# A change to a kernel

A Trainium2 kernel in raw Bass for eight cores. Each change is traced through the code before it is run; then its result is given, and at the end why.

## The inputs

The reference program's inputs, by name, type and shape, before any split over the cores:

~~~text
x: float32 [16, 256, 128]
ctx_512: float32 [16, 1601, 64]
g_xattn: float32 [1]
g_ffn: float32 [1]
L0_xattn_Wk: float32 [128, 128]
L0_xattn_bk: float32 [128]
L0_xattn_Wq: float32 [128, 128]
L0_xattn_bq: float32 [128]
L0_xattn_Wv: float32 [128, 128]
L0_xattn_bv: float32 [128]
L0_xattn_Wck: float32 [64, 128]
L0_xattn_bck: float32 [128]
L0_xattn_Wcq: float32 [128, 128]
L0_xattn_bcq: float32 [128]
L0_xattn_Wcv: float32 [64, 128]
L0_xattn_bcv: float32 [128]
L0_xattn_Wp: float32 [128, 128]
L0_xattn_bp: float32 [128]
L0_ffn_rw1: float32 [128, 512]
L0_ffn_rb1: float32 [512]
L0_ffn_rw2: float32 [512, 8]
L0_ffn_rb2: float32 [8]
L0_ffn_w1: float32 [8, 128, 512]
L0_ffn_b1: float32 [8, 512]
L0_ffn_w2: float32 [8, 512, 128]
L0_ffn_b2: float32 [8, 128]
~~~

## The kernel

This version passes the check below. Parts that the changes do not touch are left out, as marked.

~~~python
from contextlib import ExitStack
import concourse.bass as bass
from concourse import mybir
from concourse.alu_op_type import AluOpType as ALU
F32 = mybir.dt.float32
F32R = mybir.dt.float32r
BF16 = mybir.dt.bfloat16
U32 = mybir.dt.uint32
ACT = mybir.ActivationFunctionType
AX_X = mybir.AxisListType.X
CORES = 8
P = 128
T = 256
C = 128
H = 16
D = C // H
GROUP = 4
GROUPS = H // GROUP
HEAD_ROWS = 4 * D
SHIFT, SHIFT_STEP = 3, 16
VW = D + 1
PAIR = 2
EPS = 1e-5
NEG = -1.0e37
DMA = 16
LEAD = 3
EARLY = 9
WARM_UP = 24
CROSS, SELF = 0, 1
def join_stats(nc, dve, stats, joined, mean, var_eps, joined_1, joined_2, eps_done, count):
    nc.vector.tensor_tensor(joined[:, :, 0:2], stats[:, :, 1:3], stats[:, :, 4:6], ALU.add)
    nc.vector.tensor_tensor(joined[:, :, 2], stats[:, :, 1], stats[:, :, 4], ALU.subtract).then_inc(joined_1, 1)
    dve.wait_ge(joined_1, count)
    nc.vector.tensor_scalar(mean, joined[:, :, 0], 0.5, None, ALU.mult)
    nc.vector.tensor_scalar(joined[:, :, 3], joined[:, :, 1], 1.0 / C, EPS, ALU.mult, ALU.add)
    nc.vector.scalar_tensor_tensor(joined[:, :, 4], joined[:, :, 2], 0.25, joined[:, :, 2], ALU.mult,
                                   ALU.mult).then_inc(joined_2, 1)
    dve.wait_ge(joined_2, count)
    nc.vector.tensor_tensor(var_eps, joined[:, :, 3], joined[:, :, 4], ALU.add).then_inc(eps_done, 1)
def layer(nc, x, ctx_t, w, k_rows, gate_rows, out):
    B = x.shape[0]
    CK, TC = ctx_t.shape[1:]
    NCH = -(-TC // P)
    TAIL = TC - (NCH - 1) * P
    KEYS = T + TC
    KW = T + NCH * P
    STEPS = (NCH - 1) // PAIR + 2
    assert (NCH - 1) % PAIR == 0
    NG = B * GROUPS
    ALL = NG * STEPS
    QUARTERS = 4
    QW = TC // QUARTERS
    LAST_W = TC - (QUARTERS - 1) * QW
    LAST_W += LAST_W % 2
    assert QW % 2 == 0 and LAST_W <= 512
    SCALE = float(D) ** -0.5
    BANKS = 3
    SUB = B * T // P
    E, HID = w["ffn_w"].shape[0], w["rw1"].shape[1]
    M, NE = HID // P, E + 1
    HALVED = 2
    WIDE_FROM = GROUP * (ALL - 10)
    SMALL_BANK = BANKS + 1
    def score_bank(number):
        if number >= WIDE_FROM:
            return (number - WIDE_FROM) % (BANKS + 1)
        s, k = divmod(number, GROUP)
        if k < BANKS:
            return k
        done, d = divmod(s - 1, STEPS)
        small = d in (1, STEPS - LEAD) or (done, d) in ((GROUPS, 2), (GROUPS, 3), (GROUPS + 1, 3), (GROUPS + 1, 4))
        return 0 if small else SMALL_BANK
    def bank_before(number):
        before = number - 1
        while score_bank(before) != score_bank(number):
            before -= 1
        return before
    def hidden_no(e, m, b):
        return b * HALVED * M + e * M + m if e < HALVED else B * HALVED * M + (e - HALVED) * M + m
    def parts_no(e, m, b):
        return b * M + m if e == 1 else B * M + (e - HALVED) * M + m
    UNITS = [("cross", qt, i, kc) for i in range(GROUP) for qt in range(2) for kc in range(QUARTERS)]
    UNITS += [("self", qt, i, 0) for qt in range(2) for i in (0, 2)]
    NU = len(UNITS)
    HEAD_UNITS = 2 * QUARTERS
    UNITS_AHEAD = [5, 3, 4, 5, 4, 5, 5, 5]
    assert len(UNITS_AHEAD) == STEPS and sum(UNITS_AHEAD) == NU
    QSLOTS = 3
    def ahead(s):
        n, pos = divmod(s + LEAD, STEPS)
        if n == 0:
            first, last = (EARLY + (NU - EARLY) * t // (STEPS - LEAD) for t in (s, s + 1))
        else:
            first, last = sum(UNITS_AHEAD[:pos]), sum(UNITS_AHEAD[:pos + 1])
        return n + 1, list(range(first, last))
    with ExitStack() as ctx:
        def sb(name, shape, dt=F32):
            return ctx.enter_context(nc.sbuf_tensor(name, shape, dt))
        def psum(name, shape):
            return ctx.enter_context(nc.psum_tensor(name, shape, F32))
        def sem(name):
            return ctx.enter_context(nc.semaphore(name))
# ... lines 103 to 112 left out
        up_hi, up_lo = sb("up_hi", [P, NE, HID], F32R), sb("up_lo", [P, NE, HID], F32R)
        down_hi, down_lo = sb("down_hi", [P, E, M, C], F32R), sb("down_lo", [P, E, M, C], F32R)
        fb = sb("fb", [P, w["fb"].shape[1]])
        up_b = fb[:, 0:NE * M].rearrange("p (e m) -> p e m", m=M)
        rw2_sb = fb[:, NE * M:NE * M + M * E].rearrange("p (m e) -> p m e", e=E)
        rb2_row, ffn_gate_in = fb[:, NE * M + M * E:NE * M + M * E + E], fb[:, NE * M + M * E + E:NE * M + M * E + E + 1]
        b2_cols = fb[:, NE * M + M * E + E + 1:NE * M + M * E + E + 1 + E]
        ffn_gate, expert_no = sb("ffn_gate", [P, 1]), sb("expert_no", [P, E])
        x_in, xn, xn_t = sb("x_in", [P, SUB, C]), sb("xn", [P, SUB, C]), sb("xn_t", [P, B * T])
# ... lines 122 to 124 left out
        LAST_ROWS = slice(CK - 1, P)
# ... lines 126 to 129 left out
        KEY_PARTS, QUERY_PARTS = (0, 0, 1), (0, 1, 0)
# ... lines 131 to 144 left out
        ps_y = psum("ps_y", [P, 2, T])
        ps_m = psum("ps_m", [P, 512])
        k_flat = k_parts[:, :, :].rearrange("p a n -> p (a n)")
        kx_flat = kx[:, :, :].rearrange("p g n -> p (g n)")
        q_flat = [t[:, :, :, :].rearrange("p i s n -> p (i s n)") for t in q]
        v_flat = [t[:, :, :, :].rearrange("p c h d -> p (c h d)") for t in v]
        probs_flat = probs[:, :, :, :].rearrange("p a i n -> p (a i n)")
        q_parts_flat = q_parts[:, :, :, :, :].rearrange("p b a s n -> p (b a s n)")
        later_k = probs_flat[:, 0:2 * KEYS].rearrange("p (a n) -> p a n", a=2)
        later_q = xn[:, 0:2, :].rearrange("p t c -> p (t c)")
        TR, HW = B * T, M * B * T
        def carve(flat, *widths):
            edges = [sum(widths[:k]) for k in range(len(widths) + 1)]
            assert edges[-1] <= flat.shape[1]
            return [flat[:, a:b] for a, b in zip(edges, edges[1:])]
        def by_m(flat):
            return flat.rearrange("p (m t) -> p m t", t=TR)
        assert (NG - 1) % QSLOTS == 1
        hid_router, acc, rows_n, y = carve(k_flat, HW, TR, TR, TR)
        hid = [by_m(hid_router), by_m(probs_flat[:, 0:HW])]
        hid_hi = [by_m(q_flat[n][:, 0:HW]) for n in (0, 2)]
        x_hi, x_lo = carve(q_parts_flat, TR, TR)
        hid_lo_0, hid_lo_1 = carve(kx_flat[:, 0:(GROUPS - 1) * KW], HW, HW)
        hid_lo = [by_m(hid_lo_0), by_m(hid_lo_1)]
        weighed, gates_t = carve(v_flat[0], 2 * TR, TR)
        weighed, gates_t = weighed.rearrange("p (a n) -> p a n", n=TR), gates_t[0:E, :]
        spread = [t.rearrange("p (e n) -> p e n", n=TR) for t in
                  carve(q_flat[(NG - 1) % QSLOTS].bitcast(F32), 2 * TR, 2 * TR) + carve(probs_flat[:, HW:2 * HW], 2 * TR, 2 * TR)]
        rows_n, y = (t.rearrange("p (t c) -> p t c", c=C) for t in (rows_n, y))
        logits, best, best_at, best_no, diff, half_tanh, prob, pick, gates = carve(
            xn_t[:, :], SUB * E, SUB * 8, SUB * 8, SUB * 2, SUB, SUB, 2 * SUB, 2 * SUB * E, SUB * E)
        logits, best, best_at, best_no, gates = (
            t.rearrange("p (t e) -> p t e", t=SUB) for t in (logits, best, best_at.bitcast(U32), best_no, gates))
        prob = prob.rearrange("p (k t) -> p k t", k=2)
        pick = pick.rearrange("p (k t e) -> p k t e", k=2, t=SUB)
        RING_H, RING_O = BANKS, BANKS + 1
        ps_h, ps_o = ps_a, ps_s
        ps_t = ps_y[:, :, :].rearrange("p s t -> p (s t)")
        out_banks = [ps_o[:, n, :] for n in range(BANKS)] + [ps_m[:, :]]
        last_banks = [ps_o[:, 0, :], ps_o[:, 1, :]]
        score_banks = [ps_s[:, n, :] for n in range(BANKS)] + [ps_a[:, 0, :], ps_m[:, :]]
        wc_in, wa_in, wb_in, x_loaded = sem("wc_in"), sem("wa_in"), sem("wb_in"), sem("x_loaded")
        ctx_loaded = [sem(f"ctx{b}_loaded") for b in range(B)]
        idents_zero, idents_set, mask_set = sem("idents_zero"), sem("idents_set"), sem("mask_set")
        half_set, head_mask_set, ones_set, pads_set, v_ones_set = (
            sem("half_set"), sem("head_mask_set"), sem("ones_set"), sem("pads_set"), sem("v_ones_set"))
        y_zeroed, rows_zeroed = sem("y_zeroed"), sem("rows_zeroed")
        gate_set, bp_gated_set, x_plus_set = sem("gate_set"), sem("bp_gated_set"), sem("x_plus_set")
        stats_done, joined_1, joined_2, eps_done = sem("stats_done"), sem("joined_1"), sem("joined_2"), sem("eps_done")
        rstd_done, xn_done, xnt_ps, xnt_done = sem("rstd_done"), sem("xn_done"), sem("xnt_ps"), sem("xnt_done")
        qk_ps, qk_hi, qk_lo = sem("qk_ps"), sem("qk_hi"), sem("qk_lo")
        cq_ps, cq_hi, cq_lo = sem("cq_ps"), sem("cq_hi"), sem("cq_lo")
        ck_ps, ck_hi, ck_lo = sem("ck_ps"), sem("ck_hi"), sem("ck_lo")
        cv_ps, cv_done, v_ps, v_done = sem("cv_ps"), sem("cv_done"), sem("v_ps"), sem("v_done")
        kx_in = [sem(f"kx{g}_in") for g in range(GROUPS)]
        q_rows_zeroed, shift_zeroed = sem("q_rows_zeroed"), sem("shift_zeroed")
        cross_rows_in, own_rows_in, rows_in = sem("cross_rows_in"), sem("own_rows_in"), sem("rows_in")
        first_spread, spread_done = sem("first_spread"), sem("spread_done")
        later_hi, later_lo, later_k_stored = sem("later_hi"), sem("later_lo"), sem("later_k_stored")
        first_own_in = sem("first_own_in")
        unit_ready, unit_reduced = sem("unit_ready"), sem("unit_reduced")
        neg_done, shift_hi, shift_lo = sem("neg_done"), sem("shift_hi"), sem("shift_lo")
        shift_ps, shift_t_done, shift_in = sem("shift_ps"), sem("shift_t_done"), sem("shift_in")
        scores_ready, exp_done, pv_done = sem("scores_ready"), sem("exp_done"), sem("pv_done")
        probs_masked = sem("probs_masked")
        y_copied, y_turned, y_rec_done, y_scaled, y_added = (
            sem("y_copied"), sem("y_turned"), sem("y_rec_done"), sem("y_scaled"), sem("y_added"))
        yt_ps, yt_done, out_ps = sem("yt_ps"), sem("yt_done"), sem("out_ps")
        w_loaded = sem("w_loaded")
        w_hi, w_split = sem("w_hi"), sem("w_split")
        x1_done = sem("x1_done")
        fb_in = sem("fb_in")
        rows_stats_done, rows_eps_done = sem("rows_stats_done"), sem("rows_eps_done")
        rows_joined_1, rows_joined_2 = sem("rows_joined_1"), sem("rows_joined_2")
        rows_rstd_done, rows_n_done, turned = sem("rows_rstd_done"), sem("rows_n_done"), sem("turned")
        small_set = sem("small_set")
        ffn_gate_set = sem("ffn_gate_set")
        x_hi_done, x_lo_done = sem("x_hi_done"), sem("x_lo_done")
        up_ready = sem("up_ready")
        silu_done, hid_hi_done, hid_lo_done = sem("silu_done"), sem("hid_hi_done"), sem("hid_lo_done")
        logits_ps, logits_done = sem("logits_ps"), sem("logits_done")
        best_done, at_done, diff_done = sem("best_done"), sem("at_done"), sem("diff_done")
        tanh_done, prob_done, pick_done = sem("tanh_done"), sem("prob_done"), sem("pick_done")
        picked, gates_done = sem("picked"), sem("gates_done")
        gates_ps, gates_t_done = sem("gates_ps"), sem("gates_t_done")
        gates_stored, spread_in = sem("gates_stored"), [sem(f"spread{j}_in") for j in range(E // 2)]
        down_ready, weighed_done, added = sem("down_ready"), sem("weighed_done"), sem("added")
        ffn_out_ps, y_done = sem("ffn_out_ps"), sem("y_done")
        last_weighed, sum_ps, sum_added = sem("last_weighed"), sem("sum_ps"), sem("sum_added")
        y_stored = sem("y_stored")
        NCK = -(-TC // 512)
        NCV = -(-NCH // 4)
        LATER_COLS = [slice(0, T)] + [slice(T + n * 512, T + min((n + 1) * 512, TC)) for n in range(NCK)]
        LATER_AT = [2, 8, 11, 14, 16]
        assert len(LATER_AT) == len(LATER_COLS)
        CV_BANK = NCV + len(LATER_COLS)
        WEIGHED_AT = [(5, 1), (5, 3), (6, 1), (6, 3), (7, 2), (8, 0)]
        CV_AT = list(range(18, 30))
        ROUTER_STEPS = [ALL - 5, ALL - 4]
        block = ctx.enter_context(nc.Block())
        @block.sync
        def _(sp):
            def load_later_keys(g):
                rows = slice(g * GROUP * D, (g + 1) * GROUP * D)
                for a, part in enumerate(KEY_PARTS):
                    sp.dma_start(kx[a:P:4, g, 0:KEYS].bitcast(F32), k_rows[rows, part, :]).then_inc(kx_in[g], DMA)
            def load_keys(g, cols, done):
                rows = slice(g * GROUP * D, (g + 1) * GROUP * D)
                for a, part in enumerate(KEY_PARTS):
                    if done is kx_in[0] and a == 2 and cols.start == T:
                        sp.wait_ge(ck_lo, NCK)
                    if a == 0:
                        sp.wait_ge(ones_set, g + 1)
                    sp.dma_start(kx[a:P:4, g, cols].bitcast(F32), k_parts[rows, part, cols]).then_inc(done, DMA)
            def load_query_rows(n, kinds, done):
                b, g = divmod(n, GROUPS)
                rows = slice(g * GROUP * D, (g + 1) * GROUP * D)
                for a, part in enumerate(QUERY_PARTS):
                    sp.dma_start(q_rows[a:P:4, kinds, :].bitcast(F32), q_parts[rows, b, part, kinds, :].bitcast(F32)).then_inc(done, DMA)
            def load_queries(n):
                sp.wait_ge(spread_done, n)
                if n == 1:
                    sp.wait_ge(first_spread, GROUP)
                if n == GROUPS:
                    sp.wait_ge(later_lo, 1)
                load_query_rows(n, slice(0, 2), rows_in)
            def store_shift(n):
                sp.wait_ge(shift_t_done, n + 1)
                dst = q[n % QSLOTS][SHIFT:P:SHIFT_STEP, :, :, :].bitcast(F32).rearrange("p i s n -> p (i s n)")
                sp.dma_start(dst, shift_t[:, :].bitcast(F32)).then_inc(shift_in, DMA)
            def load_weights(e):
                if e == 0:
                    sp.wait_ge(ck_ps, B * NCK)
                    sp.wait_ge(cv_ps, B * NCV)
                else:
                    sp.wait_ge(w_split, e)
                src = w["rw1"] if e == 0 else w["ffn_w"][e - 1]
                sp.dma_start(w_raw[:, 0:src.shape[1]], src).then_inc(w_loaded, DMA)
# ... lines 283 to 291 left out
            sp.wait_ge(cq_lo, 1)
            load_query_rows(0, slice(CROSS, CROSS + 1), cross_rows_in)
            sp.wait_ge(ck_hi, NCK)
            load_keys(0, slice(T, KEYS), kx_in[0])
            for b in range(1, B):
                sp.wait_ge(cv_ps, NCV)
                sp.dma_start(ctx_in[0:CK, :], ctx_t[b]).then_inc(ctx_loaded[b], DMA)
            sp.wait_ge(qk_lo, 1)
            load_query_rows(0, slice(SELF, SELF + 1), own_rows_in)
            load_keys(0, slice(0, T), first_own_in)
            load_keys(1, slice(0, KEYS), kx_in[1])
            load_queries(1)
            for n, cols in enumerate(LATER_COLS):
# ... lines 305 to 307 left out
            for g in range(2, GROUPS):
                load_keys(g, slice(0, KEYS), kx_in[g])
            load_queries(2)
            load_weights(0)
# ... lines 312 to 335 left out
        def _(pe):
            read_by = {}
            def after_read(bank, reader, count):
                if bank in read_by:
                    pe.wait_ge(*read_by[bank])
                read_by[bank] = (reader, count)
# ... lines 342 to 368 left out
            def unit(n, u):
# ... lines 370 to 393 left out
                else:
                    own = slice(qt * P, (qt + 1) * P)
                    both = out.rearrange("p (h n) -> p h n", n=T)
                    pe.matmul(both[:, :, own], ident_b[:, :], mask_q[:, :].unsqueeze(1).broadcast_to([P, 2, P]),
                              start=True, stop=False, skip_group_check=True)
                    for h in range(2):
                        mm = pe.matmul(both[:, h, 0:(qt + 1) * P], q_n[:, i + h, SELF, own], kx[:, g, 0:(qt + 1) * P],
                                       start=False, stop=(h == 1), skip_group_check=True)
                mm.then_inc(unit_ready, 1)
            def pv(s):
# ... lines 404 to 418 left out
                for c in range(PAIR if d < STEPS - 1 else 1):
                    t = PAIR * d + c
                    for i in range(GROUP):
# ... lines 422 to 426 left out
                        elif t == NCH:
                            mm = pe.matmul(y_i[:, SELF, :], v_i, p_i[:, T:2 * T], start=True, stop=False)
                        else:
                            mm = pe.matmul(y_i[:, SELF, P:T], v_i, p_i[:, 0:P], start=False, stop=True)
                mm.then_inc(pv_done, 1)
            def shift_job(n):
                pe.wait_ge(shift_lo, n + 1)
                after_read("m", shift_t_done, n + 1)
                pe.transpose(ps_m[:, 0:P], shift[:, 0:P].bitcast(F32),
                             ident[:, :]).then_inc(shift_ps, 1)
            def turn_y(n):
                pe.wait_ge(y_copied, n + 1)
                after_read("m", y_scaled, n + 1)
                for st in range(2):
                    for t in range(2):
                        at = (2 * st + t) * P
                        mm = pe.transpose(ps_m[:, at:at + P], y_raw[:, st, t * P:(t + 1) * P], ident[:, :])
                mm.then_inc(y_turned, 1)
            def turn_heads(b):
                pe.wait_ge(y_added, GROUPS * (b + 1))
                after_read("m", x1_done, b + 1)
                for t in range(2):
                    mm = pe.transpose(ps_m[:, t * P:(t + 1) * P], y_tok[:, b, t, :], ident[:, :])
                mm.then_inc(yt_ps, 1)
            def project(b):
                pe.wait_ge(yt_done, b + 1)
                for t in range(2):
                    mm = pe.matmul(ps_m[:, T + t * C:T + (t + 1) * C], y_t[:, t * P:(t + 1) * P], wp, start=True, stop=True)
                mm.then_inc(out_ps, 1)
            def ck_job(b, n, name, bank):
                after_read(name, *((ck_lo, n + 1) if b == 0 else (later_hi, n + 2)))
                k0, k1 = n * 512, min((n + 1) * 512, TC)
                pe.matmul(bank[:, 0:k1 - k0], wc[:, 0:C], ctx_in[:, k0:k1], start=True, stop=True).then_inc(ck_ps, 1)
            def cv_chunk(b, ch, name, bank):
                n, at = divmod(ch, 4)
                if at == 0:
                    after_read(name, cv_done, b * NCV + n + 1)
                keys = P if ch < NCH - 1 else TAIL
                mm = pe.matmul(bank[0:keys, at * C:(at + 1) * C], ctx_in[:, ch * P:ch * P + keys],
                               wc[:, C:2 * C], start=True, stop=True)
                if at == 3 or ch == NCH - 1:
                    mm.then_inc(cv_ps, 1)
            def qk_job(b, name, bank):
                after_read(name, *((qk_lo, 1) if b == 0 else (later_hi, 1)))
                tokens = xn_t[:, b * T:(b + 1) * T]
                pe.matmul(bank[:, 0:T], wq, tokens, start=True, stop=True)
                pe.matmul(bank[:, T:2 * T], wk, tokens, start=True, stop=True).then_inc(qk_ps, 1)
            def turn_rows(b):
                pe.wait_ge(rows_n_done, b + 1)
                after_read("m", x_lo_done, b + 1)
                for t in range(2):
                    mm = pe.transpose(ps_m[:, t * P:(t + 1) * P], rows_n[:, 2 * b + t, :], ident[:, :])
                mm.then_inc(turned, 1)
            def up(e, m, b=0):
# ... lines 481 to 489 left out
                if b == 0 and m == 0:
                    pe.wait_ge(w_split, e + 1)
                cols = slice(m * P, (m + 1) * P)
                rows = slice(b * T, (b + 1) * T) if e < HALVED else slice(0, TR)
                bank = ps_h[:, (n + 1) % RING_H, 0:rows.stop - rows.start]
                pe.matmul(bank, up_hi[:, e, cols], x_hi[:, rows], start=True, stop=False)
                pe.matmul(bank, up_lo[:, e, cols], x_hi[:, rows], start=False, stop=False)
                if e < HALVED and m == 0:
                    pe.wait_ge(x_lo_done, b + 1)
                pe.matmul(bank, up_hi[:, e, cols], x_lo[:, rows], start=False, stop=True).then_inc(up_ready, 1)
            def router_down(b, t):
                if b == 0 and t == 0:
                    pe.wait_ge(fb_in, DMA)
                    pe.wait_ge(y_copied, NG)
                if t == 0:
                    pe.wait_ge(silu_done, hidden_no(0, M - 1, b) + 1)
                t += 2 * b
                for m in range(M):
                    mm = pe.matmul(ps_t[:, t * E:(t + 1) * E], hid[0][:, m, t * P:(t + 1) * P],
                                   rw2_sb[:, m, :], start=(m == 0), stop=(m == M - 1))
                if t % 2 == 1:
                    mm.then_inc(logits_ps, 1)
            def down(e, m, b=0):
                pe.wait_ge(hid_hi_done, parts_no(e, m, b) + 1)
                if m == 0:
                    if e > RING_O:
                        pe.wait_ge(weighed_done, e - RING_O)
                    elif e == 1:
                        pe.wait_ge(exp_done, GROUP * ALL)
                rows = slice(b * T, (b + 1) * T) if e < HALVED else slice(0, TR)
                bank, hs = out_banks[(e - 1) % RING_O][:, rows], e % 2
                pe.matmul(bank, down_hi[:, e - 1, m, :], hid_hi[hs][:, m, rows], start=(m == 0), stop=False)
                pe.matmul(bank, down_lo[:, e - 1, m, :], hid_hi[hs][:, m, rows], start=False, stop=False)
                pe.wait_ge(hid_lo_done, parts_no(e, m, b) + 1)
                mm = pe.matmul(bank, down_hi[:, e - 1, m, :], hid_lo[hs][:, m, rows], start=False, stop=(m == M - 1))
                if m == M - 1 and (e >= HALVED or b == B - 1):
                    mm.then_inc(down_ready, 1)
            def transpose_gates():
                pe.wait_ge(gates_done, 1)
                for t in range(SUB):
                    mm = pe.transpose(ps_t[0:E, t * P:(t + 1) * P], gates[:, t, :], ident[:, :])
                mm.then_inc(gates_ps, 1)
            def turn_sum():
                pe.wait_ge(added, E - 2)
                for t in range(SUB):
                    rows = slice(t * P, (t + 1) * P)
                    mm = pe.transpose(ps_t[:, rows], acc[:, rows], ident[:, :])
                mm.then_inc(sum_ps, 1)
            def turn_last():
                pe.wait_ge(weighed_done, E - 1)
                for b in range(B):
                    pe.wait_ge(last_weighed, b + 1)
                    for t in range(2 * b, 2 * b + 2):
                        rows = slice(t * P, (t + 1) * P)
                        mm = pe.transpose(last_banks[b][:, (t - 2 * b) * P:(t - 2 * b + 1) * P], weighed[:, E % 2, rows], ident[:, :])
                    mm.then_inc(ffn_out_ps, 1)
            s_bank = [(("s", n), ps_s[:, n, :]) for n in range(BANKS)]
            a_bank = [(("a", n), ps_a[:, n, :]) for n in range(BANKS)]
            pe.wait_ge(idents_zero, 3)
            for _ in range(WARM_UP):
                pe.matmul(ps_m[:, :], mask_q[:, :], mask_q[:, :].unsqueeze(1).broadcast_to([P, 4, P]), start=True, stop=True)
            pe.wait_ge(idents_set, 2)
            pe.wait_ge(xn_done, 1)
            after_read("m", xnt_done, 1)
            for t in range(SUB):
                mm = pe.transpose(ps_m[:, t * P:(t + 1) * P], xn[:, t, :], ident[:, :])
            mm.then_inc(xnt_ps, 1)
            pe.wait_ge(xnt_done, 1)
            pe.wait_ge(wa_in, DMA)
            after_read(a_bank[1][0], cq_lo, 1)
            pe.matmul(a_bank[1][1], wcq, xn_t[:, :], start=True, stop=True).then_inc(cq_ps, 1)
            pe.wait_ge(wc_in, DMA)
# ... lines 562 to 569 left out
            for t in range(SUB):
                mm = pe.matmul(ps_m[:, t * C:(t + 1) * C], xn_t[:, t * P:(t + 1) * P], wv, start=True, stop=True)
            mm.then_inc(v_ps, 1)
            for u in range(NU):
# ... lines 574 to 614 left out
                if s in ROUTER_STEPS:
                    up(0, ROUTER_STEPS.index(s))
                pv(s)
            up(0, RING_H - 1)
            turn_y(NG - 1)
            up(0, RING_H)
            up(1, 0)
            turn_heads(B - 1)
            up(1, 1)
            project(B - 1)
            up(1, 2)
            up(1, 3)
            router_down(0, 0)
            router_down(0, 1)
            down(1, 0)
            down(1, 1)
            turn_rows(1)
            down(1, 2)
            down(1, 3)
            for e in range(HALVED):
                for m in range(M):
                    up(e, m, 1)
            for t in range(2):
                router_down(1, t)
            for e in range(HALVED, NE):
                for m in range(M):
                    if e < E:
                        up(e, m)
                    elif m < M - 1:
                        for n in (0, 1) if m == 0 else (m + 1,):
                            up(e, n)
                    if e == 3 and m == 2:
                        transpose_gates()
                    down(e - 1, m, B - 1 if e == HALVED else 0)
            for m in range(M):
                down(E, m)
            turn_sum()
            turn_last()
        @block.scalar
        def _(act):
            def exp(s, k):
                number, i, d = GROUP * s + k, k, s % STEPS
                if k == 0 and s >= 2:
                    act.wait_ge(pv_done, s - 1)
                act.wait_ge(scores_ready, number + 1)
                n = PAIR * T if d < STEPS - 1 else P
                act.activation(probs[:, s % 2, i, 0:n], score_banks[score_bank(number)][:, 0:n], ACT.Exp, scale=SCALE).then_inc(exp_done, 1)
            def copy_y(n):
                act.wait_ge(pv_done, STEPS * (n + 1))
                if n >= 1:
                    act.wait_ge(y_turned, n)
                act.activation(y_raw[:, :, :], ps_y[:, :, :], ACT.Copy).then_inc(y_copied, 1)
            def copy_heads(b):
                act.wait_ge(yt_ps, b + 1)
                if b > 0:
                    act.wait_ge(out_ps, b)
                act.activation(y_t[:, :], ps_m[:, 0:T], ACT.Copy).then_inc(yt_done, 1)
            def shift_rows(n):
                act.wait_ge(shift_ps, n + 1)
                if n > 0:
                    act.wait_ge(shift_in, n * DMA)
                act.activation(shift_t[:, :], ps_m[:, 0:P], ACT.Copy).then_inc(shift_t_done, 1)
            def ck(n, bank):
                act.wait_ge(ck_ps, n + 1)
                k0, k1 = n * 512, min((n + 1) * 512, TC)
                act.activation(k_parts[:, 0, T + k0:T + k1].bitcast(F32R), bank[:, 0:k1 - k0], ACT.Copy).then_inc(ck_hi, 1)
            def cv(b, n, bank):
                act.wait_ge(cv_ps, b * NCV + n + 1)
                full = min(4 * n + 4, NCH - 1) - 4 * n
                a = None
                if full > 0:
                    a = act.activation(v[b][:, 4 * n:4 * n + full, :, 0:D],
                                       bank[:, 0:full * C].rearrange("p (a h d) -> p a h d", h=H, d=D), ACT.Copy)
                if 4 * n + 4 >= NCH:
                    a = act.activation(v[b][0:TAIL, NCH - 1, :, 0:D],
                                       bank[0:TAIL, full * C:(full + 1) * C].rearrange("p (h d) -> p h d", d=D), ACT.Copy)
                a.then_inc(cv_done, 1)
            def later_qk(bank):
                act.wait_ge(qk_ps, 2)
                act.activation(later_q, bank[:, 0:T], ACT.Identity, bias=bias[:, 0:1])
                act.activation(q_parts[:, 1, 0, SELF, :], bank[:, 0:T], ACT.Identity, bias=bias[:, 0:1])
                act.activation(later_k[:, 1, 0:T], bank[:, T:2 * T], ACT.Identity, bias=bias[:, 1:2])
                act.activation(later_k[:, 0, 0:T].bitcast(F32R), bank[:, T:2 * T], ACT.Identity, bias=bias[:, 1:2]
                               ).then_inc(later_hi, 1)
            def later_ck(n, bank):
                act.wait_ge(ck_ps, NCK + n)
                cols = LATER_COLS[n]
                act.activation(later_k[:, 1, cols], bank[:, 0:cols.stop - cols.start], ACT.Copy)
                act.activation(later_k[:, 0, cols].bitcast(F32R), bank[:, 0:cols.stop - cols.start], ACT.Copy).then_inc(later_hi, 1)
            def qk(bank):
                act.wait_ge(qk_ps, 1)
                act.activation(q_parts[:, 0, 0, SELF, :], bank[:, 0:T], ACT.Identity, bias=bias[:, 0:1])
                act.activation(k_parts[:, 0, 0:T].bitcast(F32R), bank[:, T:2 * T], ACT.Identity, bias=bias[:, 1:2]).then_inc(qk_hi, 1)
            def rows_hi(b):
                act.wait_ge(turned, b + 1)
                act.activation(x_hi[:, b * T:(b + 1) * T], ps_m[:, 0:T], ACT.Copy).then_inc(x_hi_done, 1)
            def rows_of(e, b):
                return slice(b * T, (b + 1) * T) if e < HALVED else slice(0, TR)
            def silu(e, m, b=0):
                n, rows = hidden_no(e, m, b), rows_of(e, b)
                act.wait_ge(up_ready, n + 1)
                if m == 0 and e == 2:
                    act.wait_ge(logits_ps, B)
                elif m == 0 and e > 2:
                    act.wait_ge(down_ready, e - 2)
                act.activation(hid[e % 2][:, m, rows], ps_h[:, (n + 1) % RING_H, 0:rows.stop - rows.start],
                               ACT.Silu, bias=up_b[:, e, m:m + 1]).then_inc(silu_done, 1)
            def hidden_hi(e, m, b=0):
                rows = rows_of(e, b)
                act.wait_ge(silu_done, hidden_no(e, m, b) + 1)
                act.activation(hid_hi[e % 2][:, m, rows], hid[e % 2][:, m, rows], ACT.Copy).then_inc(hid_hi_done, 1)
            def copy_gates_t():
                act.wait_ge(gates_ps, 1)
                act.activation(gates_t, ps_t[0:E, :], ACT.Copy).then_inc(gates_t_done, 1)
            s_bank, a_bank = [ps_s[:, n, :] for n in range(BANKS)], [ps_a[:, n, :] for n in range(BANKS)]
            act.wait_ge(xnt_ps, 1)
            act.activation(xn_t[:, :], ps_m[:, :], ACT.Copy).then_inc(xnt_done, 1)
            act.wait_ge(wa_in, DMA)
            act.wait_ge(cq_ps, 1)
# ... lines 734 to 794 left out
        def _(dve):
            def reduce_unit(n, u):
                number = NU * n + u
                dve.wait_ge(unit_ready, number + 1)
                kind, qt, i, kc = UNITS[u]
                src = ps_a[:, number % BANKS, :]
                if kind == "cross":
                    out, src = max_x[:, i, qt, kc:kc + 1], src[:, 0:QW if kc < QUARTERS - 1 else LAST_W]
                else:
                    out, src = max_s[:, i:i + 2, qt], src.rearrange("p (h n) -> p h n", n=T)[:, :, 0:(qt + 1) * P]
                nc.vector.tensor_reduce(out, src, AX_X, ALU.max).then_inc(unit_reduced, 1)
# ... lines 806 to 820 left out
            def scale_y(n):
                b, g = divmod(n, GROUPS)
                dve.wait_ge(y_turned, n + 1)
                turned = ps_m[:, :].rearrange("p (a r) -> p a r", r=32)
                nc.vector.reciprocal(y_rec[:, :], turned[:, :, D]).then_inc(y_rec_done, 1)
                dve.wait_ge(y_rec_done, n + 1)
                nc.vector.tensor_tensor(y_scaled_sb[:, :, :], turned[:, :, 0:D],
                                        y_rec[:, :].unsqueeze(2).broadcast_to([P, 4 * GROUP, D]), ALU.mult).then_inc(y_scaled, 1)
                dve.wait_ge(y_scaled, n + 1)
                halves = y_scaled_sb[:, :, :].rearrange("p (s t i) d -> p s t (i d)", s=2, t=2)
                nc.vector.tensor_tensor(y_tok[:, b, :, g * GROUP * D:(g + 1) * GROUP * D], halves[:, CROSS, :, :],
                                        halves[:, SELF, :, :], ALU.add).then_inc(y_added, 1)
            def residual(b):
                dve.wait_ge(out_ps, b + 1)
                dve.wait_ge(x_plus_set, 1)
                nc.vector.scalar_tensor_tensor(x_new[:, 2 * b:2 * b + 2, :], ps_m[:, T:2 * T].rearrange("p (t c) -> p t c", c=C),
                                               gate[:, 0:1], x_in[:, 2 * b:2 * b + 2, :], ALU.mult, ALU.add
                                               ).then_inc(x1_done, 1)
            def norm_rows(b):
                tiles = slice(2 * b, 2 * b + 2)
                dve.wait_ge(x1_done, b + 1)
                for t in range(2 * b, 2 * b + 2):
                    a = nc.vector.bn_stats(stats[:, t, :], x_new[:, t, :])
                a.then_inc(rows_stats_done, 1)
                dve.wait_ge(rows_stats_done, b + 1)
                join_stats(nc, dve, stats[:, tiles, :], joined[:, tiles, :], mean[:, tiles], var_eps[:, tiles],
                           rows_joined_1, rows_joined_2, rows_eps_done, b + 1)
            def scale_rows(b):
                dve.wait_ge(rows_rstd_done, b + 1)
                for g in range(GROUPS):
                    dve.wait_ge(kx_in[g], 3 * DMA)
                for t in range(2 * b, 2 * b + 2):
                    a = nc.vector.tensor_scalar(rows_n[:, t, :], x_new[:, t, :], mean[:, t:t + 1], rstd[:, t:t + 1],
                                                ALU.subtract, ALU.mult)
                a.then_inc(rows_n_done, 1)
            def rows_lo(b):
                dve.wait_ge(x_hi_done, b + 1)
                cols = slice(b * T, (b + 1) * T)
                nc.vector.tensor_tensor(x_lo[:, cols], ps_m[:, 0:T], x_hi[:, cols].bitcast(F32), ALU.subtract
                                        ).then_inc(x_lo_done, 1)
            def hidden_lo(e, m, b=0):
                rows = slice(b * T, (b + 1) * T) if e < HALVED else slice(0, TR)
                dve.wait_ge(hid_hi_done, parts_no(e, m, b) + 1)
                hs = e % 2
                nc.vector.tensor_tensor(hid_lo[hs][:, m, rows], hid[hs][:, m, rows], hid_hi[hs][:, m, rows].bitcast(F32),
                                        ALU.subtract).then_inc(hid_lo_done, 1)
            def weigh_expert(e):
                dve.wait_ge(down_ready, e)
                dve.wait_ge(spread_in[(e - 1) // 2], DMA)
                if e > 3:
                    dve.wait_ge(added, e - 3)
                nc.vector.scalar_tensor_tensor(acc if e == 1 else weighed[:, e % 2, :], out_banks[(e - 1) % RING_O],
                                               b2_cols[:, e - 1:e], spread[(e - 1) // 2][:, (e - 1) % 2, :], ALU.add, ALU.mult
                                               ).then_inc(weighed_done, 1)
            def weigh_last(b):
                rows = slice(b * T, (b + 1) * T)
                dve.wait_ge(down_ready, E)
                dve.wait_ge(spread_in[(E - 1) // 2], DMA)
                dve.wait_ge(added, E - 3)
                nc.vector.scalar_tensor_tensor(weighed[:, E % 2, rows], out_banks[(E - 1) % RING_O][:, rows], b2_cols[:, E - 1:E],
                                               spread[(E - 1) // 2][:, (E - 1) % 2, rows], ALU.add, ALU.mult).then_inc(last_weighed, 1)
            def best_two():
                dve.wait_ge(logits_ps, B)
                nc.vector.tensor_tensor(logits[:, :, :], ps_t[:, 0:SUB * E].rearrange("p (t e) -> p t e", e=E),
                                        rb2_row.rearrange("p (a e) -> p a e", a=1).broadcast_to([P, SUB, E]),
                                        ALU.add).then_inc(logits_done, 1)
                dve.wait_ge(small_set, 1)
                dve.wait_ge(logits_done, 1)
                for t in range(SUB):
                    a = nc.vector.max(best[:, t, :], logits[:, t, :])
                a.then_inc(best_done, 1)
                dve.wait_ge(best_done, 1)
                nc.vector.tensor_tensor(diff, best[:, :, 0], best[:, :, 1], ALU.subtract).then_inc(diff_done, 1)
                for t in range(SUB):
                    a = nc.vector.max_index(best_at[:, t, :], best[:, t, :], logits[:, t, :])
                a.then_inc(at_done, 1)
            def probabilities():
                dve.wait_ge(at_done, 1)
                nc.vector.tensor_copy(best_no[:, :, :], best_at[:, :, 0:2]).then_inc(pick_done, 1)
                dve.wait_ge(tanh_done, 1)
                nc.vector.tensor_scalar(prob[:, 0, :], half_tanh, 0.5, 0.5, ALU.mult, ALU.add)
                nc.vector.tensor_scalar(prob[:, 1, :], half_tanh, -0.5, 0.5, ALU.mult, ALU.add).then_inc(prob_done, 1)
            def pick_expert(k):
                dve.wait_ge(pick_done, 1)
                dve.wait_ge(prob_done, 1)
                for t in range(SUB):
                    a = nc.vector.tensor_scalar(pick[:, k, t, :], expert_no[:, :], best_no[:, t, k:k + 1],
                                                prob[:, k, t:t + 1], ALU.is_equal, ALU.mult)
                a.then_inc(picked, 1)
            def add_gates():
                dve.wait_ge(picked, 2)
                nc.vector.tensor_tensor(gates[:, :, :], pick[:, 0, :, :], pick[:, 1, :, :], ALU.add).then_inc(gates_done, 1)
            def add_sum():
                dve.wait_ge(sum_ps, 1)
                nc.vector.scalar_tensor_tensor(y, ps_t.rearrange("p (t c) -> p t c", c=C),
                                               ffn_gate[:, 0:1], x_new[:, :, :], ALU.mult, ALU.add).then_inc(sum_added, 1)
            def finish(b):
                tiles = slice(2 * b, 2 * b + 2)
                dve.wait_ge(ffn_out_ps, b + 1)
                dve.wait_ge(sum_added, 1)
                nc.vector.scalar_tensor_tensor(y[:, tiles, :], last_banks[b][:, 0:T].rearrange("p (t c) -> p t c", c=C),
                                               ffn_gate[:, 0:1], y[:, tiles, :], ALU.mult, ALU.add).then_inc(y_done, 1)
            def lo_part(out_lo, hi, src, bias_col):
                return nc.vector.scalar_tensor_tensor(out_lo, src, bias_col, hi, ALU.add, ALU.subtract)
            def ck(n, bank):
                dve.wait_ge(ck_hi, n + 1)
                k0, k1 = n * 512, min((n + 1) * 512, TC)
                nc.vector.tensor_tensor(k_parts[:, 1, T + k0:T + k1].bitcast(F32R), bank[:, 0:k1 - k0],
                                        k_parts[:, 0, T + k0:T + k1], ALU.subtract).then_inc(ck_lo, 1)
            def qk(bank):
                dve.wait_ge(qk_hi, 1)
                lo_part(q_parts[:, 0, 1, SELF, :], q_parts[:, 0, 0, SELF, :].bitcast(F32), bank[:, 0:T], bias[:, 0:1])
                lo_part(k_parts[:, 1, 0:T].bitcast(F32R), k_parts[:, 0, 0:T], bank[:, T:2 * T], bias[:, 1:2]).then_inc(qk_lo, 1)
# ... lines 934 to 959 left out
            for b in range(B):
                a = nc.vector.tensor_tensor(v[b][:, NCH:NCH + 2, :, 0:D],
                                            ps_m[:, b * 2 * C:(b + 1) * 2 * C].rearrange("p (t h d) -> p t h d", h=H, d=D),
                                            bv_row.rearrange("p (a h d) -> p a h d", a=1, d=D).broadcast_to([P, 2, H, D]), ALU.add)
            a.then_inc(v_done, 1)
# ... lines 965 to 985 left out
                if done == GROUPS and d == 3:
                    residual(0)
                if done == GROUPS and d == 5:
                    norm_rows(0)
                if done == GROUPS + 1 and d == 2:
                    scale_rows(0)
                if done == GROUPS + 1 and d == 4:
                    rows_lo(0)
            scale_y(NG - 1)
            residual(B - 1)
            norm_rows(1)
            for m in range(2):
                hidden_lo(1, m)
            scale_rows(1)
            for m in range(2, M):
                hidden_lo(1, m)
            rows_lo(1)
            dve.wait_ge(fb_in, DMA)
            dve.wait_ge(ffn_gate_set, 1)
            for m in range(M - 1):
                hidden_lo(1, m, 1)
            for e in range(HALVED, NE):
                if e == 2:
                    best_two()
                for m in range(M):
                    hidden_lo(*((e, m - 1) if m > 0 else (e - 1, M - 1, B - 1 if e == HALVED else 0)))
                    if e == 2 and m == 0:
                        probabilities()
                    if e == 2 and m in (1, 2):
                        pick_expert(m - 1)
                    if e == 2 and m == 3:
                        add_gates()
                    if (e, m) in WEIGHED_AT:
                        weigh_expert(WEIGHED_AT.index((e, m)) + 1)
                    if e == E and m == M - 2:
                        weigh_expert(E - 1)
            hidden_lo(E, M - 1)
            for b in range(B):
                weigh_last(b)
            add_sum()
            for b in range(B):
                finish(b)
        @block.gpsimd
        def _(pool):
            nc.gpsimd.memset(minus_half[:, :], -0.5).then_inc(half_set, 1)
            for m in (ident, ident_b):
                nc.gpsimd.memset(m[:, :], 0.0).then_inc(idents_zero, 1)
            nc.gpsimd.memset(mask_q[:, :], 0.0).then_inc(idents_zero, 1)
            pool.wait_ge(idents_zero, 3)
            for m in (ident, ident_b):
                nc.gpsimd.affine_select(out=m[:, :], in_=m[:, :], compare_op=ALU.not_equal, fill=1.0, base=0,
                                        pattern=[[-1, P]], channel_multiplier=1).then_inc(idents_set, 1)
            nc.gpsimd.memset(head_mask[:, :], 1.0).then_inc(head_mask_set, 1)
            pool.wait_ge(head_mask_set, 1)
            nc.gpsimd.affine_select(out=head_mask[:, :], in_=head_mask[:, :], compare_op=ALU.is_ge, fill=0.0, base=0,
                                    pattern=[[-HEAD_ROWS, GROUP]], channel_multiplier=1).then_inc(head_mask_set, 1)
            pool.wait_ge(head_mask_set, 2)
            nc.gpsimd.affine_select(out=head_mask[:, :], in_=head_mask[:, :], compare_op=ALU.is_ge, fill=0.0, base=HEAD_ROWS - 1,
                                    pattern=[[HEAD_ROWS, GROUP]], channel_multiplier=-1).then_inc(head_mask_set, 1)
            nc.gpsimd.memset(kx[:, 0, 0:KEYS].bitcast(F32), 1.0).then_inc(ones_set, 1)
            pool.wait_ge(half_set, 1)
            pool.wait_ge(eps_done, 1)
            nc.gpsimd.tensor_tensor(rstd[:, :], var_eps[:, :], minus_half[:, :], ALU.pow).then_inc(rstd_done, 1)
            pool.wait_ge(ck_ps, 1)
            nc.gpsimd.affine_select(out=mask_q[:, :], in_=mask_q[:, :], compare_op=ALU.is_ge, fill=NEG, base=0,
                                    pattern=[[-1, P]], channel_multiplier=1).then_inc(mask_set, 1)
            nc.gpsimd.memset(kx[:, :, KEYS:KW].bitcast(F32), 0.0).then_inc(pads_set, 1)
            for g in range(1, GROUPS):
                nc.gpsimd.memset(kx[:, g, 0:KEYS].bitcast(F32), 1.0).then_inc(ones_set, 1)
            pool.wait_ge(ones_set, GROUPS)
            for b in range(B):
                a = nc.gpsimd.memset(v[b][:, :, :, D:VW], 1.0)
            a.then_inc(v_ones_set, 1)
            pool.wait_ge(wb_in, DMA)
            pool.wait_ge(gate_set, 1)
# ... lines 1061 to 1065 left out
            def spread_queries(n):
                if n == 0:
                    pool.wait_ge(own_rows_in, 3 * DMA)
                else:
                    pool.wait_ge(rows_in, 3 * n * DMA)
                if n >= QSLOTS:
                    pool.wait_ge(scores_ready, GROUP * STEPS * (n - QSLOTS + 1))
                kinds = slice(SELF if n == 0 else CROSS, SELF + 1)
                for i in range(GROUP):
                    a = nc.gpsimd.tensor_scalar(q[n % QSLOTS][:, i, kinds, :], q_rows[:, kinds, :].bitcast(F32),
                                                head_mask[:, i:i + 1], None, ALU.mult)
                a.then_inc(spread_done, 1)
            def mask_probs(n):
                for own in range(2):
                    s = STEPS * n + STEPS - 2 + own
                    pool.wait_ge(exp_done, GROUP * (s + 1))
                    at = T * (1 - own)
                    tile = probs[:, s % 2, :, at:at + P]
                    nc.gpsimd.affine_select(out=tile, in_=tile, compare_op=ALU.is_ge, fill=0.0, base=0,
                                            pattern=[[0, GROUP], [1, P]], channel_multiplier=-1).then_inc(probs_masked, 1)
            def split_weights(e):
# ... lines 1087 to 1090 left out
                if e > 0:
                    a = nc.gpsimd.tensor_copy(down_hi[:, e - 1, :, :], raw_down)
                a.then_inc(w_hi, 1)
                pool.wait_ge(w_hi, e + 1)
                a = nc.gpsimd.tensor_tensor(up_lo[:, e, :], raw_up, up_hi[:, e, :].bitcast(F32), ALU.subtract)
                if e > 0:
                    a = nc.gpsimd.tensor_tensor(down_lo[:, e - 1, :, :], raw_down, down_hi[:, e - 1, :, :].bitcast(F32),
                                                ALU.subtract)
                a.then_inc(w_split, 1)
            def rows_rstd(b):
                pool.wait_ge(rows_eps_done, b + 1)
                tiles = slice(2 * b, 2 * b + 2)
                nc.gpsimd.tensor_tensor(rstd[:, tiles], var_eps[:, tiles], minus_half[:, tiles], ALU.pow).then_inc(rows_rstd_done, 1)
            for e in range(E):
# ... lines 1105 to 1125 left out
            for e in range(2, E):
                pool.wait_ge(weighed_done, e)
                if e > 2:
                    pool.wait_ge(added, e - 2)
                nc.gpsimd.tensor_tensor(acc, acc, weighed[:, e % 2, :], ALU.add).then_inc(added, 1)
def build(nc, a, out):
    B = a["x"].shape[0]
    gate_rows = nc.dram_tensor("gate_rows", [a["ffn_w"].shape[0], B * T], F32, kind="Internal").ap()
    k_rows = nc.dram_tensor("k_rows", [C, 2, T + a["ctx_t"].shape[2]], F32, kind="Internal").ap()
    layer(nc, a["x"], a["ctx_t"], {n: a[n] for n in ("wc", "wa", "wb", "rw1", "ffn_w", "fb")}, k_rows, gate_rows,
          out.rearrange("b t c -> (b t) c"))
def kernel(**inputs):
# ... lines 1138 to 1143 left out
    def rows(v):
        return np.repeat(v.reshape(1, -1), P, 0)
    def by_partition(v):
        return v.reshape(-1, P).T
    E, _, hid = i["w1"].shape
# ... lines 1149 to 1161 left out
    for core in range(CORES):
        mine = slice(core * per_core, (core + 1) * per_core)
        arrays = {"x": x[mine], "ctx_t": ctx_t[mine], **shared}
        in_maps.append({f"in_{n}": np.ascontiguousarray(v) for n, v in arrays.items()})
    nc = bacc.Bacc("TRN2", target_bir_lowering=False, num_devices=CORES)
    aps = {n[3:]: nc.dram_tensor(n, v.shape, _mybir.dt.from_np(v.dtype), kind="ExternalInput").ap()
           for n, v in in_maps[0].items()}
    out = nc.dram_tensor("out", aps["x"].shape, _mybir.dt.from_np(x.dtype), kind="ExternalOutput").ap()
# ... lines 1170 to 1173 left out
~~~

## The check

Each version is built for the chip and then run in the instruction-level simulator with its race detector on. The run must end, and the outputs must be finite and agree with the reference within bounds. A version can fail by a data race, a semaphore race, a deadlock, NaN or inf, wrong values, a read of memory that it has not written, or a refusal by the build. The simulator fills memory that was never written with NaN and refuses most reads of bytes that still belong to an earlier tile. The race detector takes semaphore waits and drains, with what follows from them, as order. Queue order serves between TensorE's matmuls and transposes, except in the row-tile case below; on another engine it does not order a compute instruction's write after an earlier compute instruction's read, whatever the distance. It also counts as data races, when nothing orders them, two engines on one PSUM bank and 32-partition quadrant, reads included; two matmuls from different row tiles of one tiling mode into one bank and quadrant; and two Pool instructions in which different Q7 cores both read or both write the same 16 partitions, the cores being counted from each operand's start partition. A wait on an engine's compute instruction covers its earlier compute instructions. Most reads of SBUF or PSUM bytes last written under another tensor's name are refused, padding included.

## Change 1, to the kernel above

~~~diff
--- before.py
+++ after.py
@@ -230,7 +230,7 @@
         gates_stored, spread_in = sem("gates_stored"), [sem(f"spread{j}_in") for j in range(E // 2)]
         down_ready, weighed_done, added = sem("down_ready"), sem("weighed_done"), sem("added")
         ffn_out_ps, y_done = sem("ffn_out_ps"), sem("y_done")
-        last_weighed, sum_ps, sum_added = sem("last_weighed"), sem("sum_ps"), sem("sum_added")
+        last_down, last_weighed, sum_ps, sum_added = sem("last_down"), sem("last_weighed"), sem("sum_ps"), sem("sum_added")
         y_stored = sem("y_stored")
         NCK = -(-TC // 512)
         NCV = -(-NCH // 4)
@@ -524,6 +524,16 @@
                 mm = pe.matmul(bank, down_hi[:, e - 1, m, :], hid_lo[hs][:, m, rows], start=False, stop=(m == M - 1))
                 if m == M - 1 and (e >= HALVED or b == B - 1):
                     mm.then_inc(down_ready, 1)
+            def down_last(b):
+                rows, bank, hs = slice(b * T, (b + 1) * T), out_banks[(E - 1) % RING_O], E % 2
+                pe.wait_ge(weighed_done, E - RING_O)
+                for m in range(M):
+                    pe.wait_ge(hid_hi_done, parts_no(E, m, 0) + 1)
+                    pe.matmul(bank[:, rows], down_hi[:, E - 1, m, :], hid_hi[hs][:, m, rows], start=(m == 0), stop=False)
+                    pe.matmul(bank[:, rows], down_lo[:, E - 1, m, :], hid_hi[hs][:, m, rows], start=False, stop=False)
+                    pe.wait_ge(hid_lo_done, parts_no(E, m, 0) + 1)
+                    mm = pe.matmul(bank[:, rows], down_hi[:, E - 1, m, :], hid_lo[hs][:, m, rows], start=False, stop=(m == M - 1))
+                mm.then_inc(last_down, 1)
             def transpose_gates():
                 pe.wait_ge(gates_done, 1)
                 for t in range(SUB):
@@ -646,8 +656,8 @@
                     if e == 3 and m == 2:
                         transpose_gates()
                     down(e - 1, m, B - 1 if e == HALVED else 0)
-            for m in range(M):
-                down(E, m)
+            for b in range(B):
+                down_last(b)
             turn_sum()
             turn_last()
         @block.scalar
@@ -874,7 +884,7 @@
                                                ).then_inc(weighed_done, 1)
             def weigh_last(b):
                 rows = slice(b * T, (b + 1) * T)
-                dve.wait_ge(down_ready, E)
+                dve.wait_ge(last_down, b + 1)
                 dve.wait_ge(spread_in[(E - 1) // 2], DMA)
                 dve.wait_ge(added, E - 3)
                 nc.vector.scalar_tensor_tensor(weighed[:, E % 2, rows], out_banks[(E - 1) % RING_O][:, rows], b2_cols[:, E - 1:E],
@@ -1017,12 +1027,11 @@
                         add_gates()
                     if (e, m) in WEIGHED_AT:
                         weigh_expert(WEIGHED_AT.index((e, m)) + 1)
-                    if e == E and m == M - 2:
-                        weigh_expert(E - 1)
             hidden_lo(E, M - 1)
-            for b in range(B):
-                weigh_last(b)
+            weigh_expert(E - 1)
+            weigh_last(0)
             add_sum()
+            weigh_last(1)
             for b in range(B):
                 finish(b)
         @block.gpsimd
~~~

### Trace

1. The hunks in order.
 - A new semaphore `last_down` is declared.
 - A new PE function `down_last(b)` does expert E's down product for one batch half, on columns `b*T:(b+1)*T` of `out_banks[(E - 1) % RING_O]`. It waits on `weighed_done`, `hid_hi_done` and `hid_lo_done`, and increments `last_down`.
 - The PE tail replaces M calls of `down(E, m)` by `down_last(0)` and `down_last(1)`.
 - DVE `weigh_last(b)` waits `last_down >= b + 1` in place of `down_ready >= E`.
 - DVE's tail moves `weigh_expert(E - 1)` after `hidden_lo(E, M - 1)`, and puts `add_sum()` between `weigh_last(0)` and `weigh_last(1)`.

2. Constants. `spread` has four tensors with two experts each and `WEIGHED_AT` has six entries, so E = 8 and NE = 9. `turn_last` indexes two `last_banks` by b, so B = 2. T = 256, TR = 512. `RING_O = BANKS + 1 = 4`, and `out_banks` is ps_s bank 0, ps_s bank 1, ps_s bank 2, then `ps_m`. The PE tail calls `down(1, 0)` to `down(1, 3)`, so M = 4.

3. Where does expert 8 land? `(8 - 1) % 4 = 3`, so both halves go to `ps_m`, declared `psum("ps_m", [P, 512])`. That is 512 fp32, 2 KiB: one bank. Half 0 takes columns 0:256 and half 1 takes 256:512, both over all 128 partitions, since `down_hi[:, E - 1, m, :]` has C = 128 columns. Shapes agree with the operands of `down`, and the output stays inside one bank. Each matmul is legal.

4. Does half 1's `start=True` spoil half 0? The Trainium skill's page on PSUM says the first matmul of a group clears the written bits of the whole bank but not the data. Half 0's group has made its last accumulation before half 1's first matmul, because matmuls start and complete in program order. Half 0's sums therefore survive, and this question closes on PE's order.

5. Are the entry waits of `down_last` right? `pe.wait_ge(weighed_done, E - RING_O)` waits for 4. The increments come from `weigh_expert(1)`, `(2)` and on in order, so 4 covers `weigh_expert(4)`, the last reader of `ps_m` by expert 4. `parts_no(8, m, 0) = 2*4 + 6*4 + m = 32 + m`, so the waits are 33 to 36 on both `hid_hi_done` and `hid_lo_done`. ACT and DVE produce those counts before their tails: `hidden_lo(E, M - 1)` is the 36th and is issued before `weigh_expert(7)`. On the second trip (b = 1) all these waits are already met by the first trip, so they order nothing new.

6. Who reads `ps_m` in the tail? `weigh_last(0)` reads `out_banks[(E - 1) % RING_O][:, rows]`, which is `ps_m` columns 0:256 on all partitions, after `dve.wait_ge(last_down, 1)`, `spread_in[3]` and `added >= 5`. `last_down` reaches 1 when half 0's final matmul completes (`mm.then_inc(last_down, 1)`). PE's queue then holds `down_last(1)`: 12 matmuls into `ps_m` columns 256:512.

7. Can anything order those 12 matmuls against `weigh_last(0)`? For matmuls before the read, DVE would have to wait `last_down >= 2`; it waits for 1. For matmuls after the read, PE would have to wait `last_weighed >= 1`; the only waits in `down_last` are `weighed_done >= 4`, `hid_hi_done` and `hid_lo_done`. `weigh_last(0)` increments `last_weighed`, which PE first awaits in `turn_last`, after `down_last(1)` and `turn_sum`. `hid_lo_done` 36 precedes `weigh_last(0)` on DVE, so it cannot cover it either. The wait `added >= 5` concerns Pool sums of experts 2 to 6 and carries no order on half 1.

8. Do the disjoint columns make this safe? The Trainium skill's PSUM page says TensorE writing and VectorE reading one bank and 32-partition quadrant collide even at disjoint columns, and that the guard must go by bank and quadrant. Here all four quadrants are shared. The check counts two engines on one bank and quadrant as a data race. In the earlier form `weigh_last(0)` waited `down_ready >= 8`, which the final matmul over all of `ps_m` gave; the hunk removed that order. This is a PSUM bank conflict.

9. Is there a cycle in the new DVE order? `weigh_expert(7)` needs `down_ready >= 7`, given by `down(7, 3)` in the PE loop, and `added >= 4`. Pool reaches `added = 6` after `weighed_done >= 7`. `turn_sum` waits 6, follows `down_last(1)`, which needs nothing later from DVE than `hidden_lo(8, 3)`. `add_sum` gets `sum_ps`, then `weigh_last(1)` gets `last_down = 2`, and `turn_last` gets `last_weighed` 1 and 2. No cycle.

10. Are counts still met where `down_ready` was used? It now ends at 7. Printed waits are `e - 2` in `silu`, at most 6, and `weigh_expert(e)`, at most 7. `last_down` has increments only on PE, in order, with waits on 1 and 2.

11. Other memory. `weigh_last(0)` writes `weighed[:, 0, 0:256]`, last read by Pool's add of expert 6, covered by `added >= 5`. `add_sum` touches `ps_t`, `x_new` and `y`, apart from `weighed`; ps_t is ps_y, another tensor than `ps_m`. `turn_last` writes ps_s banks 0 and 1 after `weighed_done >= 7`, which covers the readers of experts 5 and 6. All close.

12. Weighing. Semaphore counts, values and progress hold in the printed lines. The one fault is the unordered pair of step 7: PE's half 1 writes and DVE's half 0 read of `ps_m`. It has no ordering path on any schedule, and PE proceeds straight into the second half as DVE is released, so the overlap is likely in time as well. The forecast is a data race through a PSUM bank conflict between `down_last(1)` and `weigh_last(0)`.

Verdict before the run: it fails with a data race (chance of passing: 3 in 100).

### Result

The version failed with a data race.

~~~text
PsumBankConflict: PSUM bank conflict (core 0): DVE READ(ps_m) and the earlier PE WRITE(ps_m) both use PSUM bank 7, partitions 0-31, and nothing orders them: the earlier instruction is PE instruction #1707 and engine DVE is only synchronized with PE instructions through #1695.
Prior Instruction I-2778 :  PE Matmult wait:S[hid_lo_done]>=36 out=[dt.float32@ps_m_set+256:[[512, 128], [1, 256]]] in=[dt.float32r@kx_set+1792:[[7680, 128], [1, 256]], dt.float32r@down_hi_set+3968:[[4096, 128], [1, 128]]] start_tensor_calc=False stop_tensor_calc=True tile_size=(128, 128) tile_position=(0, 0)  update:S[last_down]++1
Current Instruction I-4569 : DVE TensorScalarPtr wait:S[added]>=5 out=[dt.float32@v0_set:[[2160, 128], [1, 256]]] in=[dt.float32@ps_m_set:[[512, 128], [1, 256]], dt.float32@fb_set+84:[[85, 128], [1, 1]], dt.float32@probs_set+3584:[[4096, 128], [1, 256]]] op0=AluOpType.add reverse0=False op1=AluOpType.mult reverse1=False apply_transpose=False is_tensor_scalar_addr=False is_scalar_tensor_tensor=True is_tensor_tensor_scan=False negate_second_output=False  update:S[last_weighed]++1
~~~

## Trying a fix

Step 7 found this: #1707 is `down_last(1)`'s final write, twelve matmuls past #1695; I-4569 is `weigh_last(0)` on `ps_m`, bank 7. Half 1 needs another bank, keeping the split. ps_s bank 1 serves: expert 6's reader finishes at `weighed_done` 6, and `turn_last` rewrites it after `last_weighed` 2.

~~~diff
--- before.py
+++ after.py
@@ -183,4 +183,5 @@
         out_banks = [ps_o[:, n, :] for n in range(BANKS)] + [ps_m[:, :]]
         last_banks = [ps_o[:, 0, :], ps_o[:, 1, :]]
+        half_banks = [out_banks[(E - 1) % RING_O], last_banks[1]]
         score_banks = [ps_s[:, n, :] for n in range(BANKS)] + [ps_a[:, 0, :], ps_m[:, :]]
         wc_in, wa_in, wb_in, x_loaded = sem("wc_in"), sem("wa_in"), sem("wb_in"), sem("x_loaded")
@@ -526,6 +527,6 @@
                     mm.then_inc(down_ready, 1)
             def down_last(b):
-                rows, bank, hs = slice(b * T, (b + 1) * T), out_banks[(E - 1) % RING_O], E % 2
-                pe.wait_ge(weighed_done, E - RING_O)
+                rows, bank, hs = slice(b * T, (b + 1) * T), half_banks[b], E % 2
+                pe.wait_ge(weighed_done, E - RING_O + 2 * b)
                 for m in range(M):
                     pe.wait_ge(hid_hi_done, parts_no(E, m, 0) + 1)
@@ -888,5 +889,5 @@
                 dve.wait_ge(spread_in[(E - 1) // 2], DMA)
                 dve.wait_ge(added, E - 3)
-                nc.vector.scalar_tensor_tensor(weighed[:, E % 2, rows], out_banks[(E - 1) % RING_O][:, rows], b2_cols[:, E - 1:E],
+                nc.vector.scalar_tensor_tensor(weighed[:, E % 2, rows], half_banks[b][:, rows], b2_cols[:, E - 1:E],
                                                spread[(E - 1) // 2][:, (E - 1) % 2, rows], ALU.add, ALU.mult).then_inc(last_weighed, 1)
             def best_two():
~~~

Half 0 keeps `ps_m`, and half 1 uses ps_s bank 1 after `weighed_done >= 6`. That count comes from `weigh_expert(6)` at (8, 0), before DVE waits on `last_down`, so no cycle arises. `turn_last` uses bank 0 for b = 0, and overwrites bank 1 only after `last_weighed >= 2`. No PSUM is added. The remaining risk is a left-out wait on `down_ready` 8 or another fault hidden by the first. Chance of passing: 93 in 100.

The patched version passed the check.

The run confirms that no race, deadlock or wrong value remains in the check; the patched version was not run on a chip. The patch cures the fault and keeps the halves split. The wait for `weighed_done` 6 holds back nothing: half 0 comes first on PE and already waits for `hid_lo_done` 33 to 36, which DVE gives after `weigh_expert(6)`. As the run ended, no left-out line waits for `down_ready` 8, which is never reached. No hunk was tested alone.

## Why change 1 failed

The deciding rule, from the check and the Trainium skill's PSUM page, is that TensorE and VectorE may not use one bank and quadrant at once, even at disjoint columns. Before the change, `dve.wait_ge(down_ready, E)` in `weigh_last` waited for both halves.

On a chip an actual overlap raises `PSUM_COLLISION` and gives wrong reads, by the PSUM page; overlap is likely here, not run.

The trace in hindsight. The forecast was right. Steps 7 and 8 decided it, and both hold. The recount agrees: 12 matmuls, waits 33 to 36, `added >= 5` for the sums of experts 2 to 6, `down_ready` ending at 7. The printed strides agree with E = 8 and M = 4 (8 * 4 * 128 = 4096).

The race finding did not rest on left-out lines; step 5's statement that ACT produces its counts does, since ACT's calls of `hidden_hi` are left out. The failing run confirms the unordered pair; it does not settle the absence of a cycle in step 9 or the values in step 4. The patched version keeps the same DVE order and completes with values within bounds. It does not test step 4, since its halves no longer share a bank.

To carry over. When one PSUM result is split into parts so that a reader starts after the first, check whether the later parts still go to the same bank and quadrants. If they do, a wait must order them against the reader, or they need another bank or other quadrants; disjoint columns do not separate two engines.
